# A change to a kernel

A Trainium2 kernel in raw Bass. Each change is traced through the code before it is run; then its result is given, and at the end why.

## The inputs

The reference program's inputs, by name, type and shape:

~~~text
x: float32 [32, 32, 128]
ctx_1024: float32 [32, 257, 128]
mask_1x1xSxS2_ik1: int32 [1, 1, 32, 257]
L0_xattn_Wq: float32 [128, 128]
L0_xattn_Wk: float32 [128, 128]
L0_xattn_Wv: float32 [128, 128]
L0_xattn_Wo: float32 [128, 128]
L0_xattn_bo: float32 [128]
L0_attn_q1_w: float32 [128, 128]
L0_attn_q1_b: float32 [128]
L0_attn_k1_w: float32 [128, 128]
L0_attn_k1_b: float32 [128]
L0_attn_k2_w: float32 [128, 128]
L0_attn_k2_b: float32 [128]
L0_attn_gw_w: float32 [8, 1]
L0_attn_gw_b: float32 [1]
L0_attn_sw_w: float32 [8, 1]
L0_attn_sw_b: float32 [1]
L0_attn_cp_w: float32 [128, 128]
L0_attn_cp_b: float32 [128]
L0_ffn_router_w: float32 [16, 128]
L0_ffn_bias: float32 [16]
L0_ffn_gate_w: float32 [16, 128, 128]
L0_ffn_up_w: float32 [16, 128, 128]
L0_ffn_down_w: float32 [16, 128, 128]
L0_ffn_sh_gate_w: float32 [128, 256]
L0_ffn_sh_up_w: float32 [128, 256]
L0_ffn_sh_down_w: float32 [256, 128]
L1_xattn_wq: float32 [128, 128]
L1_xattn_bq: float32 [128]
L1_xattn_wk: float32 [128, 128]
L1_xattn_bk: float32 [128]
L1_xattn_wv: float32 [128, 128]
L1_xattn_bv: float32 [128]
L1_xattn_wo: float32 [128, 128]
L1_xattn_bo: float32 [128]
L1_xattn_wnq: float32 [8, 8]
L1_xattn_bnq: float32 [8]
L1_xattn_wnk: float32 [8, 8]
L1_xattn_bnk: float32 [8]
L1_xattn_temperature: float32 [16, 1, 1]
L1_xattn_gamma: float32 [128]
L1_attn_w_qkv: float32 [384, 128]
L1_attn_w_proj: float32 [128, 128]
L1_attn_b_proj: float32 [128]
L1_attn_w_dwc: float32 [128, 3]
L1_attn_b_dwc: float32 [128]
L1_ffn_Wq: float32 [128, 128]
L1_ffn_routers: float32 [255, 128]
L1_ffn_leaf_keys: float32 [256, 128]
L1_ffn_leaf_values: float32 [256, 128]
L1_ffn_Wout_w: float32 [128, 128]
L1_ffn_Wout_b: float32 [128]
L2_attn_Wq: float32 [128, 128]
L2_attn_Wk: float32 [128, 128]
L2_attn_Wv: float32 [128, 128]
L2_attn_Wo: float32 [128, 128]
L2_attn_lambda_q1: float32 [8]
L2_attn_lambda_k1: float32 [8]
L2_attn_lambda_q2: float32 [8]
L2_attn_lambda_k2: float32 [8]
L2_ffn_Wg: float32 [128, 16]
L2_ffn_w1: float32 [16, 128, 512]
L2_ffn_w2: float32 [16, 512, 128]
L3_xattn_Wq: float32 [128, 128]
L3_xattn_b_q: float32 [128]
L3_xattn_Wk: float32 [128, 128]
L3_xattn_b_k: float32 [128]
L3_xattn_Wv: float32 [128, 128]
L3_xattn_b_v: float32 [128]
L3_xattn_Wo: float32 [128, 128]
L3_xattn_b_o: float32 [128]
L3_attn_Wk: float32 [128, 128]
L3_attn_Wq: float32 [128, 128]
L3_attn_Wv: float32 [128, 128]
L3_attn_Wo: float32 [128, 128]
L3_attn_bo: float32 [128]
L3_attn_kln_w: float32 [8]
L3_attn_kln_b: float32 [8]
L3_attn_qln_w: float32 [8]
L3_attn_qln_b: float32 [8]
L3_ffn_gate_w: float32 [128, 8]
L3_ffn_gate_b: float32 [8]
L3_ffn_w1: float32 [8, 128, 512]
L3_ffn_b1: float32 [8, 512]
L3_ffn_w2: float32 [8, 512, 128]
L3_ffn_b2: float32 [8, 128]
L3_ffn_ws1: float32 [128, 512]
L3_ffn_bs1: float32 [512]
L3_ffn_ws2: float32 [512, 128]
L3_ffn_bs2: float32 [128]
~~~

## The kernel

This version passes the check below. Parts that the changes do not touch are left out, as marked.

~~~python
from contextlib import ExitStack
import numpy as np
import concourse.bass as bass
from concourse import mybir
F32 = mybir.dt.float32
BF16 = mybir.dt.bfloat16
I32 = mybir.dt.int32
ALU = mybir.AluOpType
ACT = mybir.ActivationFunctionType
AX = mybir.AxisListType
P = 128
B, Q = 32, 32
T = B * Q
KEYS = 257
NT = T // P
# ... lines 16 to 63 left out
        rot[i, i + 1] = 1.0
    rope = [np.tile(x, (P // HD, 1)) for x in rope_tables()]
    q32 = np.arange(Q)[None, :]
    blocks = {
        "ident": p == c,
        "mean": np.full((P, P), 1.0 / P),
        "in_four": (p % 32) // HD == c // 32,
        "causal_cap": np.where(q32 <= p % 32, BIG, -BIG),
        "causal_keep": (p % 32) <= q32,
        "ones": np.ones((P, P)),
        "same_head": head == col,
        "head_mean": (head == col) / HD,
        "pair_mean": (p // 16 == c // 16) / 16.0,
        "in_two": (p % 32) // 16 == np.arange(64)[None, :] // 32,
        "rot": rot,
        "rope": np.concatenate(rope, axis=1),
        "seg_keep": np.broadcast_to(np.arange(P)[None, :] % Q != 0, (P, P)),
        "row_of": np.arange(P)[:, None] == 4 * (np.arange(2 * P)[None, :] // P) + np.arange(2 * P)[None, :] % P // 32,
        "batch_of": p // 32 == np.arange(4)[None, :],
        "g_row": p == c // 32,
        "own_head": p // 32 == (c % 32) // HD,
        "q_of": p % 32 == q32,
        "key_back": np.broadcast_to(np.arange(KEYS)[None, :] - 512.0, (P, KEYS)),
        "slot_iota": np.broadcast_to(np.arange(T)[None, :], (P, T)),
        "slot_of": p + P * np.arange(NT)[None, :],
        "until": p <= c,
        "before16": np.broadcast_to((np.arange(16)[None, :] < np.arange(16)[:, None]).reshape(1, 256), (P, 256)),
        "rest16": np.broadcast_to(15.0 - np.arange(16)[None, :], (P, 16)),
        "expert_back": np.broadcast_to(np.arange(16)[None, :] - 64.0, (P, 16)),
    }
    return {k: np.ascontiguousarray(v, dtype=np.float32) for k, v in blocks.items()}
def part_selectors(n):
    r = np.arange(3 * n)[None, :, None] % n == np.arange(n)[:, None, None]
    return np.ascontiguousarray(np.broadcast_to(r, (n, 3 * n, P))).astype(mybir.dt.np(BF16))
CONST_COLS = {}
_at = 0
for _name, _block in constant_blocks().items():
    CONST_COLS[_name] = (_at, _block.shape[1])
    _at += _block.shape[1]
CONST_WIDTH = _at
EARLY = CONST_COLS["ones"][0]
FAMILIES = {
    "q_projected": [(n, 2) for n in ("l0x_q", "l0a_q", "l1x_qa", "l1a_q", "l1f_q", "l2a_q", "l3x_q", "l3a_q")],
    "k_projected": [(n, 2) for n in ("l0x_k", "l0a_k", "l2a_k", "l3a_k")],
    "v_projected": [(n, 2) for n in ("l0x_v", "l0a_v", "l2a_v", "l3a_v")],
    "v_copied": [(n, 2) for n in ("l0x_vc", "l0a_vc", "l1a_vc", "l2a_vc", "l3a_vc")],
    "q_copied": [(n, 2) for n in ("l0x_qc", "l1f_qc", "l2a_qc", "l3a_qc")],
    "k_copied": [(n, 2) for n in ("l0x_kc", "l2a_kc", "l3a_kc")],
    "out_projected": [(n, 2) for n in ("l0x_out", "l0a_out", "l0f_out", "l1x_out", "l1a_out", "l1f_out", "l2a_out",
                                       "l3x_out", "l3a_out", "l3f_out")],
    "block_masked": [(n + "_masked", 8) for n in ("l0x", "l0a", "l0b", "l2a", "l3a")],
    "block_scores": [(n + "_scores", 4) for n in ("l0x", "l0a", "l0b", "l2a", "l3a")],
    "block_pt": [(n + "_pt", 4) for n in ("l0x", "l0a", "l0b", "l2a", "l3a")],
    "block_o": [(n + "_o", 4) for n in ("l0x", "l0a", "l0b", "l2a", "l3a")],
    "block_o_read": [(n + "_o_read", 4) for n in ("l0x", "l0a", "l0b", "l2a", "l3a")],
    "block_y": [(n + "_y", 4) for n in ("l0x", "l0a", "l0b", "l2a", "l3a")],
    "block_s_read": [(n + "_s_read", 4) for n in ("l0x", "l2a", "l3a")],
    "block_sm": [(n + "_sm", 4) for n in ("l0x", "l3a")],
    "block_exp": [(n + "_exp", 4) for n in ("l0x", "l2a", "l3a")],
    "combine_parts": [("l0f_parts", 1), ("l3f_parts", 1)],
    "combine_turned": [("l0f_turned", 2), ("l3f_turned", 2)],
    "combine_copied": [("l0f_combt", 2), ("l3f_combt", 2)],
    "router_logits": [("l0f_logits", 1), ("l2f_logits", 1), ("l3f_logits", 1)],
    "operands_prepared": [("l0a_gb", 1), ("l2x_sq", 1), ("l2a_ls", 1)],
    "queries_ready": [("l0a_qp", 2), ("l1a_qf", 2), ("l2a_qrope", 2), ("l3a_qn", 1)],
    "keys_ready": [("l0a_kp", 2), ("l1a_kf", 2), ("l2a_krope", 2), ("l3a_kn", 2)],
    "attended": [("l0a_yy", 2), ("l1a_y", 2), ("l2a_yn", 2)],
    "logits_shifted": [("l2f_lg", 1), ("l3f_lg", 1)],
    "units_weighted": [("l0f_mix", 2 + 36), ("l3f_mix", 4 + 72)],
    "to_be_summed": [("l1x_o2", 2), ("l1a_qk", 2)],
    "squared": [("l1x_sq", 2), ("l2a_sq", 2)],
    "rms_ready": [("l1x_sd", 2), ("l2a_sd", 2)],
    "rms_inverted": [("l1x_inv", 2), ("l2a_inv", 2)],
    "rms_spread": [("l1x_spread", 2), ("l2a_spread", 2)],
    "exp_ready": [("l2a_le", 1), ("l2f_e", 1), ("l3f_e", 1)],
    "activated": [("l0a_gs", 2), ("l0f_scores", 1), ("l1x_qt", 2), ("l1f_gs", 4)],
    "bank_copied": [("l0a_ec", 2), ("l1f_rc", 2), ("l2f_dc", 2), ("l3f_cc", 2)],
    "units_activated": [("l0f_silu", 2 + 36), ("l3f_gelu", 4 + 72)],
    "second_product": [("l0a_g", 2), ("l1a_qs", 2), ("l2a_qr", 2)],
    "third_product": [("l0a_r", 2), ("l2a_kr", 2)],
# ... lines 144 to 151 stand in the diff
    "ctx_c3": [("l1x_c3", 128), ("l2x_c3", 64), ("l3x_c3", 128)],
    **{"ctx_" + s: [("l1x_" + s, n), ("l3x_" + s, n)] for s, n in (
        ("k", B), ("kv", B), ("vl", 1), ("vlc", 1), ("vlast", 64), ("vlr", 16), ("vzero", 1), ("vall", B + 2), ("kall", B + 2), ("kb0", 8 * B), ("kb1", 8 * B), ("s", 4 * B), ("mx", 4 * B), ("p", 4 * B), ("t", B), ("t0", B), ("t1", B),
        ("o", B), ("om", B), ("ot", B), ("att", B), ("qb", B), ("q0", 1))},
}
FAMILY = {}
for _family, _members in FAMILIES.items():
    _n = 0
    for _name, _count in _members:
        FAMILY[_name] = (_family, _n)
        _n += _count
def build(nc, io, layers):
    ctx = ExitStack()
    with ctx:
        def sb(name, shape, dt=F32):
            return ctx.enter_context(nc.sbuf_tensor(name, shape, dt))
        sems = {}
        def sem(name):
            name = FAMILY.get(name, (name, 0))[0]
            if name not in sems:
                sems[name] = ctx.enter_context(nc.semaphore(name))
            return sems[name]
        def since(name, n):
            return n + FAMILY.get(name, (name, 0))[1]
        ps = ctx.enter_context(nc.psum_tensor("ps", [P, 8, HB], F32))
        CST = sb("CST", [P, CONST_WIDTH])
        WTS = sb("WTS", [P, len(WIDX), P])
        VEC = sb("VEC", [P, len(VECTORS)])
        X = sb("X", [P, T])
        XN = sb("XN", [P, T])
        SCRATCH = sb("SCRATCH", [P, 6, T])
        A0, A1, A2, A3, A4, A5 = (SCRATCH[:, i, :] for i in range(6))
        TOK = sb("TOK", [P, NT, P])
        CT32 = sb("CT32", [P, B, Q])
        SHARED = sb("SHARED", [P, 12416])
        def part_of_shared(at, pattern, **sizes):
            n = int(np.prod(list(sizes.values())))
            return SHARED[:, at:at + n].rearrange(pattern, **sizes)
        MASKED = part_of_shared(0, "p (b c) -> p b c", b=B, c=P)
        SM = part_of_shared(4096, "p (r h k) -> p r h k", r=2, h=32, k=Q)
        PR = part_of_shared(6144, "p (r h k) -> p r h k", r=2, h=32, k=Q)
        PT = part_of_shared(8192, "p (r c) -> p r c", r=2, c=2 * HB)
        OM = part_of_shared(10240, "p (r c) -> p r c", r=2, c=2 * HB)
        KALL = part_of_shared(0, "p (b k) -> p b k", b=B, k=KEYS)
        VLAST = part_of_shared(B * KEYS, "p (b c) -> p b c", b=B, c=P)
        DIFF = sb("DIFF", [P, 2, 16, Q])
        ST = sb("ST", [P, 4, 64])
        def cst(name):
            a, n = CONST_COLS[name]
            return CST[:, a:a + n]
        def w(name):
            return WTS[:, WIDX[name], :]
        def vec(name):
            return VEC[:, VIDX[name]:VIDX[name] + 1]
        def half(x, h):
            return x[:, h * HB:(h + 1) * HB]
        def tile4(x, t):
            return x[:, t * P:(t + 1) * P].rearrange("p (b q) -> p b q", b=4)
        def over(x, axis, n):
            y = x.unsqueeze(axis)
            shape = list(y.shape)
            shape[axis] = n
            return y.broadcast_to(shape)
        EPS = sb("EPS", [P, 4])
        ROOT = sb("ROOT", [P, 2, 64])
        WNQ = sb("WNQ", [P, P])
        WNK = sb("WNK", [P, P])
        BN = sb("BN", [P, 2])
        LASTT = sb("LASTT", [P, B])
        KCAP = sb("KCAP", [P, KEYS])
        MASKI = sb("MASKI", [P, KEYS], I32)
        INVT = sb("INVT", [P, 1])
        QB = sb("QB", [P, 2, P])
        PX = sb("PX", [P, 2, 4, KEYS])
        HEADS = QB
        CAP2 = PX[:, 0, 0, :]
        CONVW = sb("CONVW", [P, 3])
        ROUT = sb("ROUT", [P, 255])
        WG2 = sb("WG2", [P, 16])
        WG3 = sb("WG3", [P, 8])
# ... lines 232 to 269 left out
        def norm_tensor(pe, name, n, src, sq, mat, src_ready, src_count, bank=0, between=None):
            for h in HALVES:
                pe.wait_ge(sem(src_ready), since(src_ready, src_count + h + 1))
                pe.matmul(ps[:, bank + h, :], cst(mat), half(src, h), start=True, stop=True).then_inc(sem(name + "_mean"), 1)
# ... lines 274 to 283 left out
        def norm_vector(dve, name, n, src, xc, sq, mat, out, out_ready, bank=0, between=None):
            for h in HALVES:
                dve.wait_ge(sem(name + "_mean"), since(name + "_mean", 2 * n + h + 1))
                dve.tensor_tensor(half(xc, h), half(src, h), ps[:, bank + h, :], ALU.subtract).then_inc(sem(name + "_xc"), 1)
# ... lines 288 to 301 left out
        def project(pe, weight, src, banks, done, waits=()):
            for h in HALVES:
                for name, count in waits:
                    pe.wait_ge(sem(name), since(name, count + h))
                pe.matmul(ps[:, banks[h], :], weight, half(src, h), start=True, stop=True).then_inc(sem(done), 1)
# ... lines 307 to 311 left out
        def spread(pool, name, src, ready, base=0):
            for t in range(NT):
                if t % 4 == 0:
                    pool.wait_ge(sem(ready), since(ready, base + t // 4 + 1))
                pool.tensor_tensor(MASKED[:, 4 * t:4 * t + 4, :].rearrange("p b (h q) -> p b h q", h=4),
                                   over(tile4(src, t), 2, 4),
# ... lines 318 to 598 left out
        TURNS = sb("TURNS", [P, 4 * 4 * (KEYS + 2 * P)])
        def part_of_turns(at, pattern, **sizes):
            n = int(np.prod(list(sizes.values())))
            return TURNS[:, at:at + n].rearrange(pattern, **sizes)
# ... lines 603 to 768 left out
        def l0f_sync(sp):
            sp.wait_ge(sem("l0f_down"), since("l0f_down", 1))
            with sp.Fori(0, E0 // 2) as i:
                for p in range(2):
                    sp.wait_ge(sem("l0f_down"), since("l0f_down", 2 * i + p + 1))
                    sp.dma_start(EW[:, p].rearrange("p a b -> p (a b)"),
                                 io["l0f_w"][bass.ds(2 * i + p, 1), :, :].rearrange("a p c -> (a p) c")).then_inc(sem("l0f_w%d" % p), 16)
                    sp.dma_start(ESEL[0:54, p, :],
                                 io["l0f_sel"][bass.ds(2 * i + p, 1), :, :].rearrange("a p c -> (a p) c")).then_inc(sem("l0f_w%d" % p), 16)
# ... lines 778 to 786 left out
        def ctx_loads(sp, n):
            def load(b, r):
                sp.dma_start(CB[:, r, :], io["ctx"][:, bass.ds(b, 1), :].rearrange("p a k -> p (a k)"))\
                    .then_inc(sem(n + "_c%d" % r), 16)
            for r in range(RING):
                load(r, r)
            sp.wait_ge(sem(n + "_vlc"), since(n + "_vlc", 1))
            sp.wait_ge(sem(n + "_vzero"), since(n + "_vzero", 1))
            sp.dma_start(io["last_rows"], VLR[:]).then_inc(sem(n + "_vlr"), 16)
            sp.wait_ge(sem(n + "_vlr"), since(n + "_vlr", 16))
            for g in range(4):
                sp.dma_start(VLAST[g:g + 1, :, 32 * g:32 * g + 32], io["last_rows"][:, 32 * g:32 * g + 32].unsqueeze(0))\
                    .then_inc(sem(n + "_vlast"), 16)
            with sp.Fori(1, B // RING) as i:
                for r in range(RING):
                    sp.wait_ge(sem(n + "_kv"), since(n + "_kv", RING * i + r - RING + 1))
                    load(RING * i + r, r)
        def key_loads(sp, n):
            sp.wait_ge(sem(n + "_kall"), since(n + "_kall", B + 2))
            def load(b, p):
                sp.dma_start(KB[:, p, :], KALL[:, bass.ds(b, 1), :].rearrange("p a k -> p (a k)")).then_inc(sem(n + "_kb%d" % p), 16)
            load(0, 0)
            load(1, 1)
            with sp.Fori(1, B // 2) as i:
                for p in range(2):
                    sp.wait_ge(sem(n + "_s"), since(n + "_s", 4 * (2 * i + p - 1)))
                    load(2 * i + p, p)
# ... lines 814 to 837 left out
        def kv_vector(dve, n, bk, segment):
# ... lines 839 to 843 left out
            with dve.Fori(*SEGMENTS[segment]) as i:
                for r in range(RING):
                    b, p = RING * i + r, r % 2
                    place = KALL[:, bass.ds(b, 1), :].rearrange("p a k -> p (a k)")
# ... lines 848 to 854 left out
                    dve.tensor_scalar(VALL[:, bass.ds(b, 1), :].rearrange("p a c -> p (a c)"), ps[:, 6 + p, 0:2 * P], 1.0, None,
# ... lines 856 to 867 left out
        def is_static(b):
            return isinstance(b, int)
        def has(b, lag):
            return not is_static(b) or 0 <= b - lag < B
        def later(b, n):
            return not is_static(b) or b - n >= 0
        def ctx_tensor(pe, n, read):
            pe.wait_ge(sem(n + "_q0"), since(n + "_q0", 1))
            pe.wait_ge(sem(n + "_vlast"), since(n + "_vlast", 64))
            def step(b, p, i):
# ... lines 878 to 901 left out
                if has(b, 2):
                    pe.wait_ge(sem(n + "_t0"), since(n + "_t0", b - 1))
                    pe.wait_ge(sem(n + "_t1"), since(n + "_t1", b - 1))
                    def of(x, a, z):
                        x = x[:, bass.ds(b - 2, 1), a:z] if not is_static(b) else x[:, b - 2:b - 1, a:z]
# ... lines 907 to 915 left out
        def ctx_scalar(act, n, masked):
            def step(b, p, i):
                o = 1 - p
                if has(b, 0):
                    for g in range(4):
# ... lines 921 to 923 left out
                        src = PX[:, p, g, :] if masked else ps[:, g, 0:KEYS]
                        act.activation(PX[:, p, g, :], src, ACT.Exp, bias=XST[:, p, 0, g:g + 1],
# ... lines 926 to 932 left out
        def ctx_vector(dve, n, masked, queries, out, bias):
            def columns(x, b):
                return x[:, b * Q:(b + 1) * Q] if is_static(b) else x[:, bass.ds(b * Q, Q)]
# ... lines 936 to 940 left out
            def step(b, p, i):
                o = 1 - p
                if is_static(b) and b == 0:
                    spread_queries(0, 0)
                if has(b, 0) and (not is_static(b) or b + 1 < B):
                    spread_queries(b + 1, o)
                if has(b, 0):
                    for g in range(4):
                        dve.wait_ge(sem(n + "_s"), since(n + "_s", 4 * b + g + 1))
                        if masked:
# ... lines 951 to 954 left out
                            src = PX[:, p, g, :]
                        else:
                            src = ps[:, g, 0:KEYS]
                        dve.tensor_reduce(XST[:, p, 0, g:g + 1], src, AX.X, ALU.max, negate=True).then_inc(sem(n + "_mx"), 1)
# ... lines 959 to 1082 left out
        def l1a_vector(dve):
# ... lines 1084 to 1094 left out
            def features(h, x, src):
                sq = half(A4, h)
                dve.tensor_scalar(x, src, 0.0, 1e-6, ALU.max, ALU.add)
# ... lines 1098 to 1151 left out
        LP = [part_of_shared(4096 + 2048 * i, "p (t n) -> p t n", t=NT, n=256) for i in range(2)]
# ... lines 1153 to 1188 left out
        def l1f_vector(dve):
# ... lines 1190 to 1196 left out
            for level in range(1, 8):
                n = 2 ** level
                src, dst = LP[(level - 1) % 2][:, :, 0:n], LP[level % 2][:, :, 0:2 * n].rearrange("p t (n s) -> p t n s", s=2)
                dve.tensor_tensor(dst[:, :, :, 0], src, LEFT[:, :, n - 1:2 * n - 1], ALU.mult)
                dve.tensor_tensor(dst[:, :, :, 1], src, GATE[:, :, n - 1:2 * n - 1], ALU.mult)
# ... lines 1202 to 1217 left out
        def l2x_sync(sp):
            sp.wait_ge(sem("x_ready"), since("x_ready", 10))
            for t in range(NT):
                if t >= 4:
                    sp.wait_ge(sem("l2x_pv"), since("l2x_pv", t - 3))
                sp.dma_start(CX[:, t % 4], io["ctx"][:, 4 * t:4 * t + 4, :]).then_inc(sem("l2x_c%d" % (t % 4)), 16)
                sp.dma_start(CTOK[:, t % 4], io["ctx_tok"][:, 4 * t:4 * t + 4]).then_inc(sem("l2x_c%d" % (t % 4)), 16)
                if t == 3:
                    sp.wait_ge(sem("x_ready"), since("x_ready", 14))
                    sp.dma_start(LASTROW[0:1].rearrange("p b n -> p (b n)"), io["ctx_last"]).then_inc(sem("l2x_last"), 16)
        def l2x_tensor(pe):
# ... lines 1229 to 1234 left out
            for t in range(NT + 1):
# ... lines 1236 to 1239 left out
                        pe.wait_ge(sem("l2x_sim"), since("l2x_sim", t - 1))
# ... lines 1241 to 1253 left out
                if t >= 1:
# ... lines 1255 to 1267 left out
                    m.then_inc(sem("l2x_pv"), 1)
        def l2x_scalar(act):
# ... lines 1270 to 1279 left out
            for t in range(NT + 1):
# ... lines 1281 to 1288 left out
                        act.wait_ge(sem("l2x_sim"), since("l2x_sim", t - 1))
# ... lines 1290 to 1292 left out
                if t >= 1:
                    u, p = t - 1, (t - 1) % 2
                    act.wait_ge(sem("l2x_ht"), since("l2x_ht", u + 1))
                    if u >= 2:
                        act.wait_ge(sem("l2x_pv"), since("l2x_pv", u - 1))
# ... lines 1298 to 1300 left out
        def l2x_vector(dve):
# ... lines 1302 to 1312 left out
            for t in range(NT + 2):
# ... lines 1314 to 1334 left out
                                             op0=ALU.mult, op1=ALU.mult).then_inc(sem("l2x_sim"), 1)
# ... lines 1336 to 1343 left out
                if t >= 2:
                    u = t - 2
                    dve.wait_ge(sem("l2x_pv"), since("l2x_pv", u + 1))
# ... lines 1347 to 1389 left out
            dve.tensor_reduce(LSM[:, 0:2], LROW[:].rearrange("p (a b) d -> p a b d", b=2)[:, :, 0], AX.X, ALU.add).then_inc(sem("l2a_ls"), 1)
            dve.wait_ge(sem("l2a_le"), since("l2a_le", 1))
            dve.tensor_tensor(NEG_LAMBDA[:], LSM[:, 1:2], LSM[:, 0:1], ALU.subtract)
            dve.drain()
            dve.tensor_scalar(NEG_LAMBDA[:], NEG_LAMBDA[:], LAMBDA_INIT, None, ALU.subtract)
            ln_vector(dve, 7)
            rope = cst("rope").rearrange("p (k q) -> p k q", k=4)
            def rotate(x, bank, k, out, done, scale):
                for h in HALVES:
                    dve.wait_ge(sem(done[0]), since(done[0], h + 1))
                    def batches(y):
                        return y.rearrange("p (b q) -> p b q", q=Q)
                    dve.tensor_tensor(batches(half(out, h)), batches(ps[:, bank + h, :]), over(rope[:, k + 1], 1, 16), ALU.mult)
                    dve.tensor_tensor(batches(half(A5, h)), batches(half(x, h)), over(rope[:, k], 1, 16), ALU.mult)
                    dve.drain()
                    dve.tensor_tensor(half(out, h), half(out, h), half(A5, h), ALU.add)
                    dve.drain()
                    if scale:
                        dve.tensor_scalar(half(out, h), half(out, h), SHAPE_SCALE, None, ALU.mult)
                        dve.drain()
                    dve.drain().then_inc(sem(done[1]), 1)
            rotate(A0, 2, 0, A2, ("l2a_qr", "l2a_qrope"), True)
            rotate(A1, 4, 2, A3, ("l2a_kr", "l2a_krope"), False)
            block_softmax_vector(dve, "l2a", A4, False)
            inverse_vector(dve, "l2a", 0, A1, "pair_mean")
            for h in HALVES:
                dve.wait_ge(sem("l2a_spread"), since("l2a_spread", h + 1))
                dve.scalar_tensor_tensor(out=half(A0, h), in0=half(A4, h), scalar=1.0 - LAMBDA_INIT, in1=ps[:, 4 + h, :],
                                         op0=ALU.mult, op1=ALU.mult).then_inc(sem("l2a_yn"), 1)
            for h in HALVES:
                dve.wait_ge(sem("l2a_out"), since("l2a_out", h + 1))
                dve.tensor_tensor(half(X, h), ps[:, 2 + h, :], half(X, h), ALU.add).then_inc(sem("x_ready"), 1)
        def l2a_gpsimd(pool):
            spread(pool, "l2a", A3, "l2a_krope")
        DISPATCH = part_of_shared(0, "p (t s) -> p t s", t=NT, s=HB).bitcast(BF16)
        COLLECT = part_of_shared(4096, "p (s t) -> p s t", s=NT, t=HB).bitcast(BF16)
        XPARTS = part_of_shared(8192, "p (r t c) -> p r t c", r=3, t=NT, c=64).bitcast(BF16)
        YPARTS = part_of_shared(9728, "p (r t c) -> p r t c", r=3, t=NT, c=64).bitcast(BF16)
        BIGW = part_of_turns(0, "p (r c) -> p r c", r=3, c=1028)
        W4 = part_of_turns(0, "p (r c) -> p r c", r=4, c=1024)
        HR = sb("HR", [P, 2, 4, CAPACITY])
        SLOT = sb("SLOT", [P, 2, NT])
        OHB = sb("OHB", [P, P], BF16)
        UNTB = sb("UNTB", [P, 2, P], BF16)
        def three_parts(dve, x, parts, left):
            dve.tensor_copy(parts[:, 0], x)
            dve.drain()
            dve.tensor_tensor(left, x, parts[:, 0], ALU.subtract)
            dve.drain()
            dve.tensor_copy(parts[:, 1], left)
            dve.drain()
            dve.tensor_tensor(left, left, parts[:, 1], ALU.subtract)
            dve.drain()
            dve.tensor_copy(parts[:, 2], left)
            dve.drain()
        def as_tiles(x):
            return x.rearrange("p (t c) -> p t c", t=NT)
        def l2f_tensor(pe):
            ln_tensor(pe, 8)
            pe.wait_ge(sem("xn_ready"), since("xn_ready", 18))
            route_tensor(pe, WG2[:], 16).then_inc(sem("l2f_logits"), 1)
            for t in range(NT):
                m = pe.transpose(ps[:, 4 + t // 4, (t % 4) * P:(t % 4 + 1) * P], XN[:, t * P:(t + 1) * P], cst("ident"))
            m.then_inc(sem("l2f_xt"), 1)
            pe.wait_ge(sem("l2f_oh"), since("l2f_oh", 1))
            pe.matmul(ps[:, 1, 0:P], UNTB[:, 0, :], OHB[:], start=True, stop=True)
            pe.matmul(ps[:, 1, P:2 * P], UNTB[:, 1, :], OHB[:], start=True, stop=True).then_inc(sem("l2f_pre"), 1)
            for k in range(2):
                pe.wait_ge(sem("l2f_diag"), since("l2f_diag", k + 1))
                for t in range(NT):
                    m = pe.matmul(ps[:, 2 * k + t // 4, (t % 4) * P:(t % 4 + 1) * P], cst("ones"), (A3, A4)[k][:, t * P:(t + 1) * P],
                                  start=True, stop=True)
                m.then_inc(sem("l2f_row"), 1)
            pe.wait_ge(sem("l2f_disp"), since("l2f_disp", 1))
            for h in HALVES:
                n = 0
                for t in range(NT):
                    for r in range(3):
                        m = pe.matmul(ps[:, 6 + h, :], XPARTS[:, r, t, :], half(DISPATCH[:, t, :], h), start=(n == 0), stop=(n == 23))
                        n += 1
# ... lines 1470 to 1477 stand in the diff
                                      columns(A0, 2 * pair + p), start=True, stop=True)
# ... lines 1479 to 1485 stand in the diff
                    for c in range(4):
                        m = pe.matmul(ps[64 * p:64 * p + 64, 2, 0:P], HR[:, p, c, :], W4[:, 2 * q + p, 512 + c * P:512 + (c + 1) * P],
                                      start=(c == 0), stop=(c == 3))
                    m.then_inc(sem("l2f_y"), 1)
# ... lines 1490 to 1501 stand in the diff
                for t in range(NT):
                    for r in range(3):
                        m = pe.matmul(ps[:, 4 + h, :], YPARTS[:, r, t, :], half(COLLECT[:, t, :], h), start=(n == 0), stop=(n == 23))
                        n += 1
                m.then_inc(sem("l2f_out"), 1)
        def l2f_scalar(act):
            ln_scalar(act, 8)
            act.wait_ge(sem("l2f_lg"), since("l2f_lg", 1))
            act.activation(RT[:, 1, :], RT[:, 0, :], ACT.Exp).then_inc(sem("l2f_e"), 1)
            for k in range(2):
                act.wait_ge(sem("l2f_row"), since("l2f_row", k + 1))
                for h in HALVES:
                    act.copy(half((A1, A2)[k], h), ps[:, 2 * k + h, :])
                act.drain().then_inc(sem("l2f_rowc"), 1)
            for h in HALVES:
                act.wait_ge(sem("l2f_ds"), since("l2f_ds", h + 1))
                act.copy(half(A0, h), ps[:, 6 + h, :]).then_inc(sem("l2f_dc"), 1)
            act.drain().then_inc(sem("l2f_hr"), 2)
            def relu(i, p):
                act.wait_ge(sem("l2f_h"), since("l2f_h", 2 * i + p + 1))
                act.activation(HR[:, p].rearrange("p c s -> p (c s)"), ps[:, p, 0:4 * CAPACITY], ACT.Relu).then_inc(sem("l2f_hr"), 1)
            relu(0, 0)
            relu(0, 1)
            with act.Fori(1, 8) as i:
                for p in range(2):
                    act.wait_ge(sem("l2f_y"), since("l2f_y", 2 * i + p - 1))
                    relu(i, p)
        def l2f_vector(dve):
            dve.tensor_copy(UNTB[:, 0, :], cst("until"))
            dve.tensor_copy(UNTB[:, 1, :], cst("ones"))
            ln_vector(dve, 8)
            logit, e, oh, key = tiles(0), tiles(1), tiles(2), tiles(3)
            mx, total, gate, idx, loc = (RT[:, 4, 16 * k:16 * k + NT] for k in range(5))
            dve.wait_ge(sem("l2f_logits"), since("l2f_logits", 1))
            lg = ps[:, 0, 0:P].rearrange("p (t e) -> p t e", t=NT)
            dve.tensor_reduce(mx, lg, AX.X, ALU.max)
            dve.drain()
            dve.tensor_tensor(logit, lg, over(mx, 2, 16), ALU.subtract).then_inc(sem("l2f_lg"), 1)
            dve.wait_ge(sem("l2f_xt"), since("l2f_xt", 1))
            three_parts(dve, ps[:, 4:6, :].rearrange("p h (t c) -> p (h t) c", t=4), XPARTS, as_tiles(A5))
            dve.wait_ge(sem("l2f_e"), since("l2f_e", 1))
            dve.tensor_reduce(total, e, AX.X, ALU.add)
            dve.drain()
            dve.reciprocal(total, total)
            dve.drain()
            dve.tensor_tensor(e, e, over(total, 2, 16), ALU.mult)
            dve.drain()
            dve.tensor_reduce(gate, e, AX.X, ALU.max)
            dve.drain()
            dve.tensor_tensor(oh, e, over(gate, 2, 16), ALU.is_equal)
            dve.drain()
            dve.tensor_tensor(oh, oh, over(cst("expert_back"), 1, NT), ALU.mult)
            dve.drain()
            dve.tensor_reduce(idx, oh, AX.X, ALU.min)
            dve.drain()
            dve.tensor_tensor(oh, over(cst("expert_back"), 1, NT), over(idx, 2, 16), ALU.is_equal)
            dve.drain()
            dve.tensor_copy(OHB[:], RT[:, 2, :]).then_inc(sem("l2f_oh"), 1)
            dve.wait_ge(sem("l2f_pre"), since("l2f_pre", 1))
            dve.memset(key[:, 0:1, :], 0.0)
            dve.drain()
            for t in range(1, NT):
                dve.tensor_tensor(key[:, t:t + 1, :], key[:, t - 1:t, :], ps[:, 1, P + (t - 1) * 16:P + t * 16].unsqueeze(1), ALU.add)
                dve.drain()
            dve.tensor_tensor(RT[:, 3, :], RT[:, 3, :], ps[:, 1, 0:P], ALU.add)
            dve.drain()
            dve.tensor_tensor(RT[:, 3, :], RT[:, 3, :], RT[:, 2, :], ALU.mult)
            dve.drain()
            dve.tensor_reduce(loc, key, AX.X, ALU.add)
            dve.drain()
            dve.tensor_scalar(loc, loc, 1.0, None, ALU.subtract)
            dve.drain()
            slot = SLOT[:, 0, :]
            dve.tensor_scalar(slot, loc, float(CAPACITY), FAR_SLOT, ALU.is_ge, ALU.mult)
            dve.drain()
            dve.tensor_tensor(slot, slot, loc, ALU.add)
            dve.drain()
            dve.tensor_scalar(idx, idx, 64.0, float(CAPACITY), ALU.add, ALU.mult)
            dve.drain()
            dve.tensor_tensor(slot, slot, idx, ALU.add)
            dve.drain()
            dve.tensor_tensor(as_tiles(A3), over(cst("ident"), 1, NT), over(slot, 2, P), ALU.mult).then_inc(sem("l2f_diag"), 1)
            dve.tensor_tensor(as_tiles(A4), over(cst("ident"), 1, NT), over(gate, 2, P), ALU.mult).then_inc(sem("l2f_diag"), 1)
            for t in range(NT):
                dve.tensor_scalar(DISPATCH[:, t, :], cst("slot_iota"), slot[:, t:t + 1], None, ALU.is_equal)
            dve.drain().then_inc(sem("l2f_disp"), 1)
            dve.wait_ge(sem("l2f_rowc"), since("l2f_rowc", 1))
            for t in range(NT):
                dve.tensor_scalar(COLLECT[:, t, :], A1, cst("slot_of")[:, t:t + 1], None, ALU.is_equal)
            dve.drain().then_inc(sem("l2f_yc"), 1)
            with dve.Fori(0, 8) as i:
                dve.wait_ge(sem("l2f_y"), since("l2f_y", 2 * i + 2))
                dve.tensor_scalar(A5[:, bass.ds(P * i, P)], ps[:, 2, 0:P], 1.0, None, ALU.mult).then_inc(sem("l2f_yc"), 1)
            dve.drain()
            three_parts(dve, as_tiles(A5), YPARTS, as_tiles(A3))
            dve.drain().then_inc(sem("l2f_yp"), 1)
            dve.wait_ge(sem("l2f_rowc"), since("l2f_rowc", 2))
            for h in HALVES:
                dve.wait_ge(sem("l2f_out"), since("l2f_out", h + 1))
                dve.tensor_tensor(half(A3, h), ps[:, 4 + h, :], half(A2, h), ALU.mult)
# ... lines 1602 to 1617 stand in the diff
            ln_tensor(pe, 9, kv)
            project(pe, w("L3_xattn_Wq"), XN, (2, 3), "l3x_q", [("xn_ready", 19)])
            kv(2)
            ctx_tensor(pe, "l3x", "_p")
            pe.wait_ge(sem("l3x_att"), since("l3x_att", B))
            for h in HALVES:
                pe.matmul(ps[:, h, :], w("L3_xattn_Wo"), half(A2, h), start=True, stop=True).then_inc(sem("l3x_out"), 1)
        def l3x_scalar(act):
            ln_scalar(act, 9)
            ctx_scalar(act, "l3x", False)
        def l3x_vector(dve):
            def kv(segment):
                kv_vector(dve, "l3x", vec("L3_xattn_b_k"), segment)
            ln_vector(dve, 9, kv)
            for h in HALVES:
                dve.wait_ge(sem("l3x_q"), since("l3x_q", h + 1))
                dve.tensor_scalar(half(A1, h), ps[:, 2 + h, :], vec("L3_xattn_b_q"), SHAPE_SCALE, ALU.add, ALU.mult)
            kv(2)
            dve.drain().then_inc(sem("l3x_q0"), 1)
            ctx_vector(dve, "l3x", False, A1, A2, vec("L3_xattn_b_v"))
            add_to_residual(dve, "l3x_out", (0, 1), vec("L3_xattn_b_o"))
        def l3x_gpsimd(pool):
            kv_gpsimd(pool, "l3x", 20)
        def l3x_sync(sp):
            ctx_loads(sp, "l3x")
            key_loads(sp, "l3x")
        def l3a_tensor(pe):
            ln_tensor(pe, 10)
            project(pe, w("L3_attn_Wq"), XN, (4, 5), "l3a_q", [("xn_ready", 21)])
            project(pe, w("L3_attn_Wk"), XN, (6, 7), "l3a_k")
            for t in range(NT):
                m = pe.matmul(ps[:, t // 4, (t % 4) * P:(t % 4 + 1) * P], XN[:, t * P:(t + 1) * P], w("L3_attn_Wv"), start=True, stop=True)
                if t % 4 == 3:
                    m.then_inc(sem("l3a_v"), 1)
            pe.wait_ge(sem("l3a_vc"), since("l3a_vc", 2))
            norm_tensor(pe, "hn", 0, A3, A1, "head_mean", "l3a_qc", 0)
            norm_tensor(pe, "hn", 1, A4, A1, "head_mean", "l3a_kc", 0, 4)
            pe.wait_ge(sem("l3a_qn"), since("l3a_qn", 1))
            block_tensor(pe, "l3a", A3, TOK, "_s_read")
            for h in HALVES:
                pe.wait_ge(sem("l3a_y"), since("l3a_y", 2 * h + 2))
                pe.matmul(ps[:, h, :], w("L3_attn_Wo"), half(A5, h), start=True, stop=True).then_inc(sem("l3a_out"), 1)
        def l3a_scalar(act):
            ln_scalar(act, 10)
            for h in HALVES:
                act.wait_ge(sem("l3a_q"), since("l3a_q", h + 1))
                act.copy(half(A3, h), ps[:, 4 + h, :]).then_inc(sem("l3a_qc"), 1)
            for h in HALVES:
                act.wait_ge(sem("l3a_k"), since("l3a_k", h + 1))
                act.copy(half(A4, h), ps[:, 6 + h, :]).then_inc(sem("l3a_kc"), 1)
            for h in HALVES:
                act.wait_ge(sem("l3a_v"), since("l3a_v", h + 1))
                act.copy(half_tok(TOK, h), ps[:, h, :]).then_inc(sem("l3a_vc"), 1)
            norm_scalar(act, "hn", 0, A0, A1, "head_mean", EPS[:, 0:1])
            norm_scalar(act, "hn", 1, A0, A1, "head_mean", EPS[:, 0:1], 4)
            block_softmax_scalar(act, "l3a", True)
        def l3a_vector(dve):
            ln_vector(dve, 10)
            norm_vector(dve, "hn", 0, A3, A0, A1, "head_mean", A3, "l3a_qm")
            dve.drain()
            dve.tensor_scalar(A3, A3, vec("L3_attn_qln_w"), vec("L3_attn_qln_b"), ALU.mult, ALU.add)
            dve.drain()
            dve.tensor_scalar(A3, A3, SHAPE_SCALE, None, ALU.mult).then_inc(sem("l3a_qn"), 1)
            norm_vector(dve, "hn", 1, A4, A0, A1, "head_mean", A4, "l3a_qm", 4)
            dve.drain()
            dve.tensor_scalar(A4, A4, vec("L3_attn_kln_w"), vec("L3_attn_kln_b"), ALU.mult, ALU.add)
            dve.drain().then_inc(sem("l3a_kn"), 2)
            block_softmax_vector(dve, "l3a", A5, True)
            add_to_residual(dve, "l3a_out", (0, 1), vec("L3_attn_bo"))
        def l3a_gpsimd(pool):
            spread(pool, "l3a", A4, "l3a_kn")
        E3 = 9
        ESEL3 = sb("ESEL3", [32, 3, P], BF16)
        B2 = sb("B2", [E3, P])
        COMB9 = sb("COMB9", [E3, T])
        def l3f_tensor(pe):
            ln_tensor(pe, 11)
            pe.wait_ge(sem("xn_ready"), since("xn_ready", 24))
            route_tensor(pe, WG3[:], 8).then_inc(sem("l3f_logits"), 1)
            turn_parts_tensor(pe, 3 * E3, "l3f")
# ... lines 1698 to 1788 left out
        def l3f_sync(sp):
            def load(e, r):
                src = io["l3f_w"][bass.ds(e, 1)] if not is_static(e) else io["l3f_w"][e:e + 1]
                sel = io["l3f_sel"][bass.ds(e, 1)] if not is_static(e) else io["l3f_sel"][e:e + 1]
                sp.dma_start(BIGW[:, r, :], src.rearrange("a p c -> (a p) c")).then_inc(sem("l3f_w%d" % r), 16)
                sp.dma_start(ESEL3[0:3 * E3, r, :], sel.rearrange("a p c -> (a p) c")).then_inc(sem("l3f_w%d" % r), 16)
            sp.wait_ge(sem("l3x_att"), since("l3x_att", B))
            load(0, 0)
            load(1, 1)
            sp.wait_ge(sem("l3f_used"), since("l3f_used", 1))
            load(2, 2)
            with sp.Fori(1, E3 // 3) as i:
                for r in range(3):
                    sp.wait_ge(sem("l3f_used"), since("l3f_used", 3 * i + r - 1))
                    load(3 * i + r, r)
# ... lines 1804 to 1817 left out
        def _(sp):
            first = 4
            sp.dma_start(WTS[:, 0:first, :], io["weights"][:, 0:first, :]).then_inc(sem("ld_w0"), 16)
            sp.dma_start(CT32[:], io["ctx32"]).then_inc(sem("ld_ctx32"), 16)
            sp.dma_start(CST[:, 0:EARLY], io["constants"][:, 0:EARLY]).then_inc(sem("ld_cst"), 16)
            sp.dma_start(VEC[:], io["vectors"]).then_inc(sem("ld_cst"), 16)
            sp.dma_start(X[:], io["x"]).then_inc(sem("ld_x"), 16)
            sp.dma_start(CST[:, EARLY:], io["constants"][:, EARLY:]).then_inc(sem("ld_small"), 16)
            sp.dma_start(LASTT[:], io["ctx_last_t"]).then_inc(sem("ld_small"), 16)
            sp.dma_start(WTS[:, first:, :], io["weights"][:, first:, :]).then_inc(sem("ld_w1"), 16)
            sp.dma_start(RW0[:], io["rw0"]).then_inc(sem("ld_small"), 16)
            sp.dma_start(ROW[:], io["rows"]).then_inc(sem("ld_small"), 16)
            sp.dma_start(WG2[:], io["wg2"]).then_inc(sem("ld_small"), 16)
            sp.dma_start(WG3[:], io["wg3"]).then_inc(sem("ld_small"), 16)
            sp.dma_start(B2[:], io["b2"]).then_inc(sem("ld_small"), 16)
            sp.dma_start(CONVW[:], io["convw"]).then_inc(sem("ld_small"), 16)
            sp.dma_start(ROUT[:], io["rout"]).then_inc(sem("ld_small"), 16)
            sp.dma_start(LROW[:].rearrange("p a d -> p (a d)"), io["lrow"]).then_inc(sem("ld_small"), 16)
            sp.dma_start(WNQ[:], io["wnq"]).then_inc(sem("ld_small"), 16)
            sp.dma_start(WNK[:], io["wnk"]).then_inc(sem("ld_small"), 16)
            for g in range(4):
                sp.dma_start(MASKI[32 * g:32 * g + 32, :], io["mask"]).then_inc(sem("ld_small"), 16)
# ... lines 1840 to 1843 left out
            sp.dma_start(io["out"], X[:]).then_inc(sem("stored"), 16)
# ... lines 1845 to 1867 left out
def kernel(**inputs):
# ... lines 1869 to 1903 left out
    arrays["l2f_w"] = np.concatenate([f["L2_ffn_w1"], w2], axis=2)
# ... lines 1905 to 1917 left out
    feeds, io = {}, {}
    for name, x in arrays.items():
        x = np.ascontiguousarray(x)
        feeds["in_" + name] = x
        io[name] = nc.dram_tensor("in_" + name, x.shape, mybir.dt.from_np(x.dtype), kind="ExternalInput").ap()
    io["last_rows"] = nc.dram_tensor("last_rows", (B, P), F32).ap()
    io["out"] = nc.dram_tensor("out_x", (P, T), F32, kind="ExternalOutput").ap()
    build(nc, io, LAYERS)
    r = _run(nc, [feeds], core_ids=[0])
    return np.ascontiguousarray(r.results[0]["out_x"].T).reshape(B, Q, P)
~~~

## The check

Each version is built for the chip and then run in the instruction-level simulator with its race detector on. The run must end, and the outputs must be finite and agree with the reference within bounds. A version can fail by a data race, a semaphore race, a deadlock, NaN or inf, wrong values, a read of memory that it has not written, or a refusal by the build. The simulator fills memory that was never written with NaN and refuses most reads of bytes that still belong to an earlier tile. The race detector takes semaphore waits and drains, with what follows from them, as order. Queue order serves between TensorE's matmuls and transposes, except in the row-tile case below; on another engine it does not order a compute instruction's write after an earlier compute instruction's read, whatever the distance. It also counts as data races, when nothing orders them, two engines on one PSUM bank and 32-partition quadrant, reads included; two matmuls from different row tiles of one tiling mode into one bank and quadrant; and two Pool instructions in which different Q7 cores both read or both write the same 16 partitions, the cores being counted from each operand's start partition. A wait on an engine's compute instruction covers its earlier compute instructions. Most reads of SBUF or PSUM bytes last written under another tensor's name are refused, padding included.

## Change 1, to the kernel above

~~~diff
--- before.py
+++ after.py
@@ -144,8 +144,8 @@
     "summed": [("l1x_var", 2), ("l1a_den", 2), ("l2a_var", 2)],
     "turned": [("l0a_e", 2), ("l1f_t", 4), ("l2f_xt", 1), ("l3f_ct", 2)],
     "expert_units": [("l0f_gate", 36), ("l2f_h", 16), ("l3f_h", 72)],
-    "expert_w0": [("l0f_w0", 288), ("l2f_w0", 64), ("l3f_w0", 96)],
-    "expert_w1": [("l0f_w1", 288), ("l2f_w1", 64), ("l3f_w1", 96)],
+    "expert_w0": [("l0f_w0", 288), ("l2f_w0", 128), ("l3f_w0", 96)],
+    "expert_w1": [("l0f_w1", 288), ("l2f_w1", 128), ("l3f_w1", 96)],
     "ctx_c0": [("l1x_c0", 128), ("l2x_c0", 64), ("l3x_c0", 128)],
     "ctx_c1": [("l1x_c1", 128), ("l2x_c1", 64), ("l3x_c1", 128)],
     "ctx_c2": [("l1x_c2", 128), ("l2x_c2", 64), ("l3x_c2", 128)],
@@ -1470,8 +1470,8 @@
                 m.then_inc(sem("l2f_ds"), 1)
             pe.wait_ge(sem("l2f_dc"), since("l2f_dc", 2))
             def hidden(pair, q, i):
+                pe.wait_ge(sem("l2f_w%d" % q), since("l2f_w%d" % q, 32 * i + 32))
                 for p in range(2):
-                    pe.wait_ge(sem("l2f_w%d" % (2 * q + p)), since("l2f_w%d" % (2 * q + p), 16 * i + 16))
                     pe.wait_ge(sem("l2f_hr"), since("l2f_hr", 2 * pair + p + 1))
                     for c in range(4):
                         m = pe.matmul(ps[:, p, c * CAPACITY:(c + 1) * CAPACITY], W4[:, 2 * q + p, c * P:(c + 1) * P],
@@ -1479,7 +1479,8 @@
                     m.then_inc(sem("l2f_h"), 1)
             def columns(x, e):
                 return x[:, e * CAPACITY:(e + 1) * CAPACITY] if is_static(e) else x[:, bass.ds(CAPACITY * e, CAPACITY)]
-            def outputs(pair, q):
+            def outputs(pair, q, i):
+                pe.wait_ge(sem("l2f_v%d" % q), since("l2f_v%d" % q, 32 * i + 32))
                 pe.wait_ge(sem("l2f_yc"), since("l2f_yc", pair + 1))
                 for p in range(2):
                     pe.wait_ge(sem("l2f_hr"), since("l2f_hr", 2 * pair + p + 3))
@@ -1490,12 +1491,12 @@
             hidden(0, 0, 0)
             with pe.Fori(0, 3) as i:
                 hidden(2 * i + 1, 1, i)
-                outputs(2 * i, 0)
+                outputs(2 * i, 0, i)
                 hidden(2 * i + 2, 0, i + 1)
-                outputs(2 * i + 1, 1)
+                outputs(2 * i + 1, 1, i)
             hidden(7, 1, 3)
-            outputs(6, 0)
-            outputs(7, 1)
+            outputs(6, 0, 3)
+            outputs(7, 1, 3)
             pe.wait_ge(sem("l2f_yp"), since("l2f_yp", 1))
             for h in HALVES:
                 n = 0
@@ -1602,16 +1603,19 @@
                 dve.drain()
                 dve.tensor_tensor(half(X, h), half(X, h), half(A3, h), ALU.add).then_inc(sem("x_ready"), 1)
         def l2f_sync(sp):
-            def load(e, p):
-                src = io["l2f_w"][bass.ds(e, 1)] if not is_static(e) else io["l2f_w"][e:e + 1]
-                sp.dma_start(W4[:, p], src.rearrange("a p c -> (a p) c")).then_inc(sem("l2f_w%d" % p), 16)
-            sp.wait_ge(sem("l2x_pv"), since("l2x_pv", NT))
-            for p in range(4):
-                load(p, p)
+            def load(e, r, at, name):
+                sp.dma_start(W4[:, r, at:at + 512], io["l2f_w"][bass.ds(e, 1), :, at:at + 512].rearrange("a p c -> (a p) c"))\
+                    .then_inc(sem("l2f_%s%d" % (name, r // 2)), 16)
+            for q in range(2):
+                for at, name in ((0, "w"), (512, "v")):
+                    load(2 * q, 2 * q, at, name)
+                    load(2 * q + 1, 2 * q + 1, at, name)
             with sp.Fori(1, 4) as i:
-                for p in range(4):
-                    sp.wait_ge(sem("l2f_y"), since("l2f_y", 4 * i + p - 3))
-                    load(4 * i + p, p)
+                for q in range(2):
+                    for at, name, used in ((0, "w", "l2f_h"), (512, "v", "l2f_y")):
+                        sp.wait_ge(sem(used), since(used, 4 * i + 2 * q - 2))
+                        for p in range(2):
+                            load(4 * i + 2 * q + p, 2 * q + p, at, name)
         def l3x_tensor(pe):
             def kv(segment):
                 kv_tensor(pe, "l3x", w("L3_xattn_Wk"), w("L3_xattn_Wv"), "_kall", segment)
~~~

### Trace

1. The diff, hunk by hunk.
   - FAMILIES: the `l2f_w0` and `l2f_w1` shares in `expert_w0` and `expert_w1` go from 64 to 128, which shifts the base of `l3f_w0` and `l3f_w1`.
   - `hidden`: one wait on `l2f_w%d % q` for `32 * i + 32` replaces one wait per `p` on four semaphores.
   - `outputs`: gains the parameter `i` and a wait on the new names `l2f_v0` and `l2f_v1`.
   - PE calls: pass `i`, and 3 for the tail.
   - `l2f_sync`: each expert's weights arrive as two 512-column halves in `W4`; refills wait on `l2f_h` for the first half and `l2f_y` for the second. The line `sp.wait_ge(sem("l2x_pv"), since("l2x_pv", NT))` is gone.

2. Family bases. Does 128 match the increments? Semaphore `l2f_w0` receives the first halves of `W4` rows 0 and 1, 2 DMAs of 16 on each visit. There is one visit before the loop and three in `Fori(1, 4)`, so 4 * 32 = 128. `l2f_w1` is the same with rows 2 and 3. For `l3f_w0`, `since` now adds 288 + 128 = 416, which is what stands on the semaphore when l3f begins. The counts agree.

3. Waits in `hidden`. First trip: `hidden(0, 0, 0)` waits for 32, both loads of visit 0. `hidden(2 * i + 1, 1, i)` at i = 0 waits for `l2f_w1` at 32. `hidden(2 * i + 2, 0, i + 1)` at i = 1 handles pair 4 and waits for 32 * 2 + 32 = 96, visit 2 of q = 0. `hidden(7, 1, 3)` waits for 128.
   Two DMAs in flight share one semaphore; can a partial count pass? The wait always takes the whole sum of the loads issued so far, provided the next visit is not issued early. The next visit of q is held by `l2f_h`, traced in step 4, so only complete sums satisfy it. The Trainium skill's page on DMA warns exactly of counts filled by a later DMA; that does not arise here.

4. Refill of the first half. The SP waits for `l2f_h` at `4 * i + 2 * q - 2`. At i = 1, q = 0 that is 2: pair 0 has incremented twice, once per `p`, each on the last of its four matmuls. At i = 1, q = 1 it is 4, pair 1. At i = 2, q = 0 it is 6, pair 2. At i = 3, q = 1 it is 12, pair 5, the last user of rows 2 and 3 before pair 7. In each case the pair that read columns 0:512 of those rows is finished, and it had itself waited for the previous full count. The refill is ordered after both.

5. Refill of the second half. The same numbers on `l2f_y`: `outputs` reads `W4[:, 2 * q + p, 512 + ...]` and increments once per `p`. At i = 1, q = 0 the wait for 2 means pair 0 has its outputs done.
   Could the SP's order block the PE? At i = 1, q = 0 the SP waits for `l2f_y` 2 before it turns to q = 1. The PE reaches `outputs(0, 0, 0)` after `hidden(1, 1, 0)`, whose weights were loaded before the loop, so this is met. `hidden(2, 0, 1)` needs `l2f_w0` at 64, issued after `l2f_h` 2. The SP then needs `l2f_h` 4, already met, and `l2f_y` 4 from `outputs(1, 1, 0)`, which comes after `hidden(2, ...)`. No cycle. The tail `outputs(6, 0, 3)` and `outputs(7, 1, 3)` wait for 128 on `l2f_v0` and `l2f_v1`, which get 4 * 32.

6. New names and operands. `l2f_v0` and `l2f_v1` stand in no family, so `sem` makes a semaphore for each, with base 0, in place of those of `l2f_w2` and `l2f_w3`. The total of semaphores cannot be formed, since many users are in left-out lines. `bass.ds(e, 1)` with a Python integer is used already by `load(r, r)` in `ctx_loads`. Source and destination are both [128, 512]; source columns 0:512 and 512:1024 lie within the concatenation of `w1` and `w2`. These are ordinary SP copies.

7. The removed wait. What did it protect? `W4 = part_of_turns(0, ..., r=4, c=1024)` covers columns 0 to 4095 of `TURNS`, whose width is `4 * 4 * (KEYS + 2 * P)` = 16 * 513 = 8208. In l2x, `CX[:, t % 4]` receives 4 batches of 257 columns, 4 slots: 16 * 257 = 4112. The rest, 16 * 256 = 4096, has the size for `CTOK`, four slots of four batches. The definitions of `CX` and `CTOK` are left out, but the width of `TURNS` fits those two rings exactly. If `CX` lies first, `W4` falls wholly within it; if `CTOK` lies first, `W4` covers it.

8. Does another line order the first W4 loads after l2x? The SP's last waits in `l2x_sync` are, at t = 4, `l2x_pv` at 1, and at t = 7, `l2x_pv` at 7 - 3 = 4. `l2x_pv` is incremented once for each u from 0 to 7. So when the SP leaves `l2x_sync`, only tiles 0 to 3 are known to be consumed. The loads for t = 4, 5, 6, 7 into slots 0 to 3 have been issued; nothing on the SP waits for their semaphores `l2x_c0` to `l2x_c3`.
   The changed `l2f_sync` opens with `load(0, 0, 0, "w")` and no wait. All eight halves go out at once. The old wait, `NT` = 8, demanded the consumption of tiles 4 to 7 as well.
   No sync function of l2a appears in the printed part, and lines 1347 to 1389 and 1840 to 1843, where one or a barrier might stand, are left out. The removed line would be idle if such an order existed.

9. Following it with columns, taking `CX` first. Slot 0 is columns 0 to 1027; `W4` row 0 is 0 to 1023, and its first half 0 to 511. The DMA for t = 4 writes slot 0 and the PE still has to use it at t = 4. The weight DMA writes the same bytes with no semaphore between them. Slot 3, columns 3084 to 4111, is written by the t = 7 load issued just before, and `W4` row 3, columns 3072 to 4095, overlays it. The Trainium skill's DMA page states that two DMAs, even on one queue, are not ordered and that the completion semaphore is the only order. So there are both unordered writes and unordered writes against l2x's reads. With `CTOK` first the same holds, since its readers in the later `l2x_pv` products come after count 4.
   The PE's waits on `l2f_w0` stand only before the later reads of `W4`; they do not hold back the writes.

10. Weighing. Counts, refills and tail waits in the l2f loop hold. The first loads have lost their only printed order after l2x's use of `TURNS`, and the overlap is there on every schedule. Spoiled tiles in l2x would give wrong values as well, but the detector meets the unordered accesses first. A refusal is possible but nothing printed shows it. The forecast is a data race on `TURNS`, between the `W4` loads and the l2x ring.

Verdict before the run: it fails with a data race (chance of passing: 5 in 100).

### Result

The version failed with a data race.

~~~text
RaceCondition: Single-core race (core 0)
WRITE(TURNS) without proper synchronization with prior op READ(TURNS) which is PE instruction #2201, but this WRITE is only synchronized with PE instructions through #2200. The current op is SDMA packets on HWDGE queue of SP (qSPDynamicHW) engines 0,1,2,3,4,5,6,7,8,9,10,11,12,13,14,15 (#145 on engine 0).
Prior Instruction I-2489 :  PE Matmult wait:S[l2x_sim]>=4 out=[dt.float32@ps_set+512:[[4096, 32], [1, 257]]] in=[dt.float32@TURNS_set+1028:[[8208, 128], [1, 257]], dt.float32@XN_set+640:[[1024, 128], [1, 32]]] start_tensor_calc=True stop_tensor_calc=True tile_size=(128, 32) tile_position=(0, 0) 
Current Instruction I-227 :  SP DMACopy out=[dt.float32@TURNS_set+1024:[[8208, 128], [1, 512]]] in=[dt.float32@in_l2f_w_set+131072:[[1024, 128], [1, 512]]] queue=qSPDynamicHW mode=Copy oob_is_err=True cce_op=AluOpType.bypass single_packet=False ant_dge_precooked=True  update:S[expert_w0]+=16
~~~

## Trying a fix

Step 8 found it. I-227 writes TURNS from 1024, `W4` row 1's first half; I-2489 reads TURNS+1028 with XN+640, tile 5 in `CX` slot 1. `l2x_sync` leaves only `l2x_pv` 4 awaited. The removed wait for `NT` must return before every first load.

~~~diff
--- before.py
+++ after.py
@@ -1604,4 +1604,5 @@
                 dve.tensor_tensor(half(X, h), half(X, h), half(A3, h), ALU.add).then_inc(sem("x_ready"), 1)
         def l2f_sync(sp):
+            sp.wait_ge(sem("l2x_pv"), since("l2x_pv", NT))
             def load(e, r, at, name):
                 sp.dma_start(W4[:, r, at:at + 512], io["l2f_w"][bass.ds(e, 1), :, at:at + 512].rearrange("a p c -> (a p) c"))\
~~~

`l2x_pv` 8 follows the PE's last l2x product, so all eight first half-loads come after the reads of both rings and the DMAs those reads awaited. The wait was there before the change and adds no count or space. The refills, the sums of 32 and the family base 128 recount correctly, and the SP and PE waits form no cycle. The two new semaphores already passed the build. A fault hidden behind this race is the remaining risk. Chance of passing: 94 in 100.

The patched version passed the check.

The run confirms that the restored wait closes the race and that nothing behind it fails; the patched version was not run on a chip. It cures the fault and keeps the split loads. The cause says "must return before every first load", but row 0's loads lie in slot 0, whose key reads `l2x_pv` 4 already covers. The wait could stand after `load(0, 0, 0, "w")`; the patch gives up that overlap, as the original did.

## Why change 1 failed

The deciding rule is in the code: one buffer, two uses, and no wait between them that covers the last reads of the first use. The DMA page of the Trainium skill has the issuing sequencer do the waiting. Before the change, the wait for all `NT` increments of `l2x_pv` protected these lines. A chip would be harmed: weights could replace keys before the matmul reads them (not run).

The trace in hindsight. The forecast was right. Steps 7 and 8 decided it: the overlap, and a last SP wait of only 4.

Step 8 is too coarse in "only tiles 0 to 3 are known to be consumed". That holds of whole tiles but not of the keys: the fourth increment is made in the tensor engine's pass t = 4, after that pass's key reads.

Step 9 is false for slot 0 in "the PE still has to use it at t = 4" and "with no semaphore between them": `l2x_pv` at 4 orders the first load after those reads, and the report falls on the second load, row 1. Step 10 is too wide for the same reason in "have lost their only printed order": the wait for `l2x_pv` 4 remains, and it covers row 0 but not rows 1 to 3.

The layout was open because the definitions of `CX` and `CTOK` are left out. The reported read, 257 columns wide, settles that `CX` lies first. The doubt over a barrier in left-out lines is settled too: none ordered this write.

To carry over. When a change rewrites a load routine and drops its opening wait, find what else lives in the destination buffer, and check whether the waits that the issuing queue has already made, on this semaphore or another, cover the former user's last reads of those bytes.
